# A change to a kernel

A Trainium2 kernel in Tile. Each change is traced through the code before it is run; then its result is given, and at the end why.

## The inputs

From the reference program:

~~~python
kernel_name = 'mk_metaformer_d2_conv_nchw128_67af74'
~~~

The reference program's inputs, by name, type and shape:

~~~text
x: float32 [4, 128, 128, 128]
L0_conv_w_off: float32 [18, 128, 3, 3]
L0_conv_w_conv: float32 [128, 128, 3, 3]
L0_ffn_router_w: float32 [128, 8]
L0_ffn_router_b: float32 [8]
L0_ffn_expert_w: float32 [8, 128, 128]
L0_ffn_expert_b: float32 [8, 128]
L1_conv_alphas: float32 [128, 128]
L1_conv_betas: float32 [128, 128]
L1_ffn_gate_w: float32 [64, 128]
L1_ffn_gate_b: float32 [64]
L1_ffn_weight1: float32 [64, 129, 512]
L1_ffn_weight2: float32 [64, 513, 128]
~~~

## The kernel

This version passes the check below. Parts that the changes do not touch are left out, as marked.

~~~python
from contextlib import ExitStack
import concourse.bass as bass
import concourse.tile as tile
from concourse import mybir
from concourse.masks import make_identity
from concourse._compat import with_exitstack
F32 = mybir.dt.float32
I32 = mybir.dt.int32
U32 = mybir.dt.uint32
AF = mybir.ActivationFunctionType
ALU = mybir.AluOpType
AX = mybir.AxisListType
PSUM = bass.MemoryType.PSUM
DRAM = bass.MemoryType.DRAM
P = 128
NB = 4
# ... lines 17 to 20 left out
HID = 512
NJ = HID // P
TOPK = 8
KEPT = TOPK // 2
EC = 4
NC = E1 // EC
LATE = NB - 1
TAPS = 9
EPS_C = 1e-6
EPS_T = 1e-5
# ... lines 31 to 37 stand in the diff
    [("sT", 3, 2), ("xg", 1, 2)],
    [("x1T", 1, 3), ("x1T", 1, 3), ("x1T", 1, 3), ("x1", 1, 4)],
    [("x1", 1, 4), ("x1", 1, 4), ("x1", 1, 4), ("x2", 1, 2)],
    [("x2", 1, 2), ("lq", 1, 2), ("lq", 1, 2), ("xn1", 1, 1)],
# ... lines 42 to 48 stand in the diff
FILL = "fill"
DONE = "done"
class InOrder:
    def __init__(self, tc, engine):
        self.tc, self.engine = tc, engine
    def __getattr__(self, name):
        issue = getattr(self.engine, name)
        def issued(*args, **kwargs):
# ... lines 57 to 64 left out
class Turns:
    def __init__(self):
        self.slot = 0
        self.hop = 1
# ... lines 69 to 71 left out
    def start(self, job, wait=0, later=False):
        self.jobs.append([job, self.slot + wait, False, later])
    def resume(self, one):
# ... lines 75 to 78 left out
        one[2] = what is FILL
        one[1] = self.slot + (0 if one[2] else what)
        return True
    def steps(self):
        ready = self.jobs[:]
        while ready:
            ready = [one for one in ready if one[1] <= self.slot and not one[2] and self.resume(one)]
    def fill(self):
        self.filled[self.slot] = self.filled.get(self.slot, 0) + 1
    def fills(self, spare):
        for one in sorted(self.jobs, key=lambda one: one[3]):
            while one[2]:
                taken = sum(self.filled.get(self.slot - i, 0) for i in range(self.hop))
                if taken + spare >= BANKS or self.filled.get(self.slot, 0) + 2 >= BANKS:
                    return
                self.fill()
                if not self.resume(one):
                    break
def row_groups():
    groups = []
    for g in range(31):
        y, z = 1 + 2 * g, 126 - 2 * g
        groups.append(([y, y + 1, z, z + 1], [3, 2, 1, 0], [(0, y, 2), (2, z, 2)]))
    groups.append(([63, 64, 65, 0], [2, 1, 0, 3], [(0, 63, 3), (3, 0, 1)]))
    return groups
def runs_of(runs, first, step):
    if len({n for _, _, n in runs}) > 1:
        return [(slice(s, s + n), first(y, n)) for s, y, n in runs]
    (_, y, n), (_, z, _) = runs
    ap = first(y, n)
    dims = list(ap.ap)
    return [
        (
            slice(0, 2 * n),
            bass.AP(ap.tensor, ap.offset, [dims[0], [(z - y) * step, 2]] + dims[1:]),
# ... lines 114 to 116 left out
def metaformer_kernel(
    ctx: ExitStack,
    tc: tile.TileContext,
    x: bass.AP,
    w_off: bass.AP,
    w_conv: bass.AP,
    router_w: bass.AP,
    router_b: bass.AP,
    expert_w: bass.AP,
    expert_b: bass.AP,
    alphas: bass.AP,
    gate_w: bass.AP,
    gate_b: bass.AP,
    weight1: bass.AP,
    weight2: bass.AP,
    out: bass.AP,
):
    nc = tc.nc
    out_cm = out.rearrange("b c h w -> b c (h w)")
    const = ctx.enter_context(tc.tile_pool(name="const", bufs=1))
    dram = ctx.enter_context(tc.tile_pool(name="dram", bufs=1, space=DRAM))
# ... lines 138 to 152 left out
    index = [const.tile([P, KEPT], I32, name=f"index{b}") for b in range(NB)]
    val = [const.tile([P, KEPT], F32, name=f"val{b}") for b in range(NB)]
    with ExitStack() as main:
        wts = main.enter_context(tc.tile_pool(name="wts", bufs=1))
        phase_a, sampling = (main.enter_context(ExitStack()) for _ in range(2))
        pa = phase_a.enter_context(tc.tile_pool(name="pa", bufs=2, side="right"))
        pt = phase_a.enter_context(tc.tile_pool(name="pt", bufs=1, side="right"))
        pb = main.enter_context(tc.tile_pool(name="pb", bufs=2))
        pw = sampling.enter_context(tc.tile_pool(name="pw", bufs=2))
        pg = sampling.enter_context(tc.tile_pool(name="pg", bufs=AHEAD))
        p_x = main.enter_context(tc.tile_pool(name="p_x", bufs=BANKS, space=PSUM))
        p_s = main.enter_context(tc.tile_pool(name="p_s", bufs=1, space=PSUM))
        tabs = main.enter_context(tc.tile_pool(name="tabs", bufs=2, space=DRAM))
        def bank(shape, name):
            return p_x.tile(shape, F32, name=name, tag="bank")
# ... lines 168 to 192 stand in the diff
                    bufs=3 * P // CB // 2,
                )
            def load(self, t):
                self.xc[t] = pa.tile([P, RB, P], F32, name="xc", tag="xc")
                eng.sync.dma_start(
# ... lines 198 to 211 stand in the diff
            for q in (P // CB // 2 - 1 - i, P // CB // 2 + i):
                first.rooms[q] = first.room(q)
        first.load(0)
        first.load(1)
        woff_sb = wts.tile([P, 3, P // 2], F32, name="woff_sb")
        nc.vector.memset(woff_sb, 0.0)
        nc.sync.dma_start(out=woff_sb[:, :, 0 : 6 * TAPS], in_=w_off)
        wconv_sb = wts.tile([P, TAPS, P], F32, name="wconv_sb")
        nc.sync.dma_start(out=wconv_sb, in_=w_conv)
        rw_sb = wts.tile([P, E0], F32, name="rw_sb")
        nc.sync.dma_start(out=rw_sb, in_=router_w)
        rb_bc = wts.tile([P, E0], F32, name="rb_bc")
        nc.sync.dma_start(out=rb_bc, in_=router_b.unsqueeze(0).to_broadcast([P, E0]))
        ew_sb = wts.tile([P, E0, P], F32, name="ew_sb")
        nc.sync.dma_start(out=ew_sb, in_=expert_w.rearrange("e d c -> d e c"))
        eb_sb = wts.tile([4 * E0, 4, P], F32, name="eb_sb")
# ... lines 228 to 230 left out
        zeros = wts.tile([P, 2 * P], F32, name="zeros")
        nc.vector.memset(zeros, 0.0)
        pads = [wts.tile([P, 4, P + 2], F32, name=f"pad{i}") for i in range(4)]
        for pad in pads:
            nc.vector.memset(pad, 0.0)
        flat_pads = [pad.rearrange("p y x -> p (y x)")[:, 0:HID].unsqueeze(1) for pad in pads]
        aT_sb = wts.tile([P, P], F32, name="aT_sb")
        nc.sync.dma_start(out=aT_sb, in_=alphas)
        gwT_sb = wts.tile([P, 2 * E1], F32, name="gwT_sb")
        gb_sb = wts.tile([P, 1], F32, name="gb_sb")
        for h in range(2):
            nc.sync.dma_start(out=gwT_sb[:, h * E1 : (h + 1) * E1], in_=gate_w)
            nc.sync.dma_start(out=gb_sb[h * E1 : (h + 1) * E1], in_=gate_b.unsqueeze(1))
        flip = wts.tile([P, P], F32, name="flip")
        nc.gpsimd.memset(flip, 0.0)
        for base in (0, -P):
            nc.gpsimd.affine_select(
                out=flip,
                in_=flip,
                compare_op=ALU.not_equal,
                fill=1.0,
                base=base,
# ... lines 253 to 258 stand in the diff
        by_i = wts.tile([P, CB, 3, 3], I32, name="by_i")
        nc.gpsimd.iota(by_i, pattern=[[1, CB], [1, 3], [0, 3]], base=0, channel_multiplier=0)
        by = wts.tile([P, CB, TAPS], F32, name="by")
        nc.vector.tensor_copy(by, by_i.rearrange("p y a b -> p y (a b)"))
        bx_i = wts.tile([P, 3, 3], I32, name="bx_i")
        nc.gpsimd.iota(bx_i, pattern=[[0, 3], [1, 3]], base=0, channel_multiplier=1)
        bx = wts.tile([P, TAPS], F32, name="bx")
        nc.vector.tensor_copy(bx, bx_i.rearrange("p a b -> p (a b)"))
        e_i = wts.tile([P, E0], I32, name="e_i")
        nc.gpsimd.iota(e_i, pattern=[[1, E0]], base=0, channel_multiplier=0)
        e_f = wts.tile([P, E0], F32, name="e_f")
# ... lines 270 to 281 left out
        def scales(pool, mv, n, eps, tag):
# ... lines 283 to 288 left out
            eng.vector.scalar_tensor_tensor(nb, mv[:, :, 0], -1.0, r, ALU.mult, ALU.mult)
            return r, nb
        def normalise(src, dst, n, rn):
            r, nb = rn
            for i in range(n):
                eng.scalar.activation(
                    dst(i), src(i), AF.Identity, bias=nb[:, i : i + 1], scale=r[:, i : i + 1]
                )
        def transposes(src, n, by=None):
            tr = bank([P, n, P], "tr")
            for i in range(n):
                if by is None:
                    eng.tensor.transpose(tr[:, i, :], src(i), ident)
                else:
                    eng.tensor.matmul(
                        tr[:, i, :], lhsT=src(i), rhs=by, is_transpose=True, start=True, stop=True
                    )
            return tr
        centre = wts.tile([P, P], F32, name="centre")
        eng.vector.tensor_scalar(centre, ident, -1.0 / P, None, ALU.add)
        for w in [rw_sb] + [ew_sb[:, 4 * h : 4 * h + 4, :] for h in range(2)]:
# ... lines 310 to 320 stand in the diff
            while len(padded) < 2:
                yield 1
            yield 1
            yield FILL
            po = bank([P, 4, P], "po")
            for k in range(3):
                for h in range(2):
                    eng.tensor.matmul(
                        po[h * P // 2 : (h + 1) * P // 2],
                        lhsT=woff_sb[:, k, :],
                        rhs=pads[(2 * t + h) % 4][:, :, k : k + P],
# ... lines 332 to 337 stand in the diff
            yield 1
            q, i0 = divmod(RB * t, CB)
            while im.offsets < t or im.placed < q - 1:
                yield 1
            im.offsets = t + 1
            yield FILL
            tr = bank([P, 4, 2, P // 2], "tr")
            for i in range(4):
                eng.tensor.transpose(
                    tr[:, i].rearrange("p h o -> p (h o)"), os[:, i, :], ident
                )
            yield turns.hop
            if i0 == 0:
                im.z[q] = pa.tile([P, CB + 2, 6 * TAPS], F32, name=f"z{im.b}_{q}", tag="z")
                if q == 0:
                    eng.vector.memset(im.z[q][:, 0, :], 0.0)
                else:
                    eng.scalar.copy(im.z[q - 1][:, CB + 1, :], tr[:, 0, 0, 0 : 6 * TAPS])
            eng.scalar.copy(
                im.z[q][:, 1 + i0 : 1 + i0 + RB, :].rearrange("p (h i) o -> p h i o", h=2),
                tr[:, :, :, 0 : 6 * TAPS].rearrange("p i h o -> p h i o"),
            )
            if i0 == 0 and q > 0:
                eng.scalar.copy(im.z[q][:, 0, :], im.z[q - 1][:, CB, :])
                turns.start(positions(im, q - 1), 1)
            if RB * t + RB == P:
                eng.vector.memset(im.z[q][:, CB + 1, :], 0.0)
                turns.start(positions(im, q), 1)
        def again(im, t):
# ... lines 367 to 402 stand in the diff
                for i in range(0, 4, 2):
                    yield from stats(pa, [raw[:, i + j, :] for j in range(2)], mv[:, i : i + 2], "a")
                    if i == 0 and turns.hop > 1:
                        yield 1
# ... lines 407 to 417 stand in the diff
                            ALU.mult,
# ... lines 419 to 436 stand in the diff
                yield turns.hop
# ... lines 438 to 468 stand in the diff
            yield 0
            eng.vector.tensor_copy(lo, li)
            yield 1
            eng.vector.tensor_tensor(up, lo, pos, ALU.is_gt)
            yield 0
            eng.vector.tensor_tensor(lo, lo, up, ALU.subtract)
# ... lines 475 to 485 stand in the diff
            rows = slice(q * CB, (q + 1) * CB)
            z = im.z.pop(q).rearrange("p y (a o) -> p y a o", a=3)
            off = pt.tile([P, CB, 2 * TAPS], F32, name="off", tag="off")
            eng.vector.tensor_tensor(off, z[:, 0:CB, 0, :], z[:, 1 : CB + 1, 1, :], ALU.add)
            yield 0
            eng.vector.tensor_tensor(off, off, z[:, 2 : CB + 2, 2, :], ALU.add)
            im.placed = q + 1
            yield 1
            off = off.rearrange("p y (k d) -> p y k d", d=2)
            py = pt.tile([P, CB, TAPS], F32, name="py", tag="py")
            eng.vector.scalar_tensor_tensor(
                py, by, float(q * CB), off[:, :, :, 0], ALU.add, ALU.add
            )
            px = pt.tile([P, CB, TAPS], F32, name="px", tag="px")
            eng.vector.tensor_tensor(
# ... lines 501 to 518 stand in the diff
            base = turns.slot
            im.left = P // RB + 1 + P // CB
            for t in range(P // RB + 1):
                while turns.slot < base + int(t * pitch):
                    yield 1
                turns.start(block(im, t))
        def later_offsets(im):
            for t in range(im.direct, P // RB):
                turns.start(again(im, t))
                yield SPACE
        class Group:
            def __init__(self, im, number, rows, minus, runs):
                self.im, self.b, self.number = im, im.b, number
                self.rows, self.minus, self.runs = rows, minus, runs
            def begin(self):
                self.xg = pb.tile([P, 4, P], F32, name="xg", tag="xg")
                for s, rows in runs_of(
                    self.runs,
                    lambda y, n: x[self.b, :, y : y + n, :].rearrange("c y x -> c (y x)"),
                    P,
                ):
# ... lines 540 to 555 stand in the diff
                    eng.tensor.matmul(sums, lhsT=ident, rhs=self.xg, start=True, stop=False)
                for i in range(3):
                    eng.tensor.matmul(
                        sums,
                        lhsT=wconv_sb[:, k0 + i, :],
                        rhs=sT[:, i],
                        start=False,
                        stop=(k0 + i + 1 == TAPS),
# ... lines 564 to 566 left out
                if k0 + 3 == TAPS:
                    yield turns.hop
                    yield from mixed(self)
        class Row:
            def __init__(self, group, s):
                self.group, self.s = group, s
                self.y = group.rows[s]
# ... lines 574 to 580 stand in the diff
                    k = self.k0 + i
                    eng.gpsimd.indirect_dma_start(
                        out=self.g[:, i].rearrange("p s c -> p (s c)"),
                        out_offset=None,
                        in_=self.row.group.im.table,
                        in_offset=bass.IndirectOffsetOnAxis(
# ... lines 587 to 617 stand in the diff
                if s == 0:
                    group.sT = pb.tile([P, 3, 4, P], F32, name="sT", tag="sT")
                eng.scalar.copy(group.sT[:, :, s, :], self.tr)
                if s == 3:
                    turns.start(group.convolved(self.k0, group.sT))
        exps = []
        def mixed(group):
            b, minus, runs = group.b, group.minus, group.runs
            x1T = pb.tile([P, 4, P], F32, name="x1T", tag="x1T", bufs=3)
            eng.scalar.copy(x1T, sums)
            yield 1
            yield FILL
            tr = transposes(lambda i: x1T[:, i, :], 4)
            yield turns.hop
            x1 = pb.tile([P, 4, P], F32, name="x1", tag="x1", bufs=4)
            eng.scalar.copy(x1, tr)
            yield 1
            mv = stats_tile(pb, 4, "b")
            for s in range(0, 4, 2):
                if s == 2:
                    yield 1
                yield from stats(pb, [x1[:, s + i, :] for i in range(2)], mv[:, s : s + 2], "b")
            yield FILL
            pl = bank([P, 4, E0], "pl")
# ... lines 642 to 646 left out
            yield turns.hop - 1
            eng.vector.reciprocal(rs, rs)
            yield 0
            rs_e = rs.unsqueeze(2).to_broadcast([P, 4, E0])
            lg = pb.tile([P, 4, E0], F32, name="lg", tag="lg")
            eng.vector.tensor_tensor(lg, pl, rs_e, ALU.mult)
            yield 0
            eng.vector.tensor_tensor(lg, lg, rb_bc.unsqueeze(1).to_broadcast([P, 4, E0]), ALU.add)
# ... lines 655 to 662 left out
            eng.vector.tensor_tensor(e2, m8[:, :, 1], m8[:, :, 0], ALU.subtract)
# ... lines 664 to 673 left out
            eng.vector.tensor_scalar(share[:, :, 0], e2, 1.0, None, ALU.add)
# ... lines 675 to 677 left out
            eng.vector.tensor_tensor(share[:, :, 1], e2, share[:, :, 0], ALU.mult)
            yield 0
            oh = pb.tile([P, 4, 2, E0], F32, name="oh", tag="oh")
            eng.vector.tensor_tensor(
                oh.rearrange("p s j e -> p (s j) e"),
                e_f.unsqueeze(1).to_broadcast([P, 8, E0]),
                ix.rearrange("p s j -> p (s j)").unsqueeze(2).to_broadcast([P, 8, E0]),
# ... lines 685 to 687 left out
            eng.vector.tensor_tensor(
                oh.rearrange("p s j e -> p (s j) e"),
                oh.rearrange("p s j e -> p (s j) e"),
                share.rearrange("p s j -> p (s j)").unsqueeze(2).to_broadcast([P, 8, E0]),
                ALU.mult,
# ... lines 693 to 695 left out
            eng.vector.tensor_tensor(gate, oh[:, :, 0, :], oh[:, :, 1, :], ALU.add)
            yield 0
            scaled = pb.tile([P, 4, E0], F32, name="scaled", tag="scaled")
            eng.vector.tensor_tensor(scaled, gate, rs_e, ALU.mult)
            yield 1
            yield FILL
            pg_t = bank([4 * E0, P], "pg_t")
            eng.tensor.transpose(pg_t, gate.rearrange("p s e -> p (s e)"), ident)
            yield turns.hop
            gT = pb.tile([4 * E0, P], F32, name="gT", tag="gT")
            eng.scalar.copy(gT, pg_t)
            yield 1
            filled = []
            def experts():
                for n in range(9):
                    yield FILL
                    pe = bank([P, 4, P], "pe")
# ... lines 713 to 720 left out
                    filled.append((turns.slot + turns.hop, pe))
# ... lines 722 to 726 left out
            for n in range(9):
                yield 1
                while added:
                    row = added.pop()
                    yield from stats(pb, [x1[:, row, :]], mv[:, row : row + 1], "c")
                while not filled or filled[0][0] > turns.slot:
                    yield 1
                pe = filled.pop(0)[1]
                if n == 0:
                    eng.vector.tensor_tensor(x1, x1, pe, ALU.add)
                    continue
                s, h = (n - 1) // 2, (n - 1) % 2
                if s % 2 and turns.hop == 1:
                    part = own.tile([P, 4, P], F32, name="part", tag="part", bufs=2)
                    for e in range(4):
                        eng.scalar.activation(
                            part[:, e, :],
                            pe[:, e, :],
                            AF.Copy,
                            scale=scaled[:, s, 4 * h + e : 4 * h + e + 1],
# ... lines 747 to 751 left out
                    ):
                        eng.gpsimd.tensor_tensor(to, to, by, ALU.add)
                    if h == 1:
                        added.append(s)
                    continue
                for e in range(4):
                    eng.vector.scalar_tensor_tensor(
# ... lines 759 to 762 left out
                        ALU.mult,
                        ALU.add,
# ... lines 765 to 770 left out
            yield from behind
            for row in added:
                yield from stats(pb, [x1[:, row, :]], mv[:, row : row + 1], "c")
            rn = yield from scales(pb, mv, 4, eps_c, "c")
            yield 1
            xn1 = pb.tile([P, 4, P], F32, name="xn1", tag="xn1", bufs=1)
            normalise(lambda i: x1[:, i, :], lambda i: xn1[:, i, :], 4, rn)
            yield 1
            yield FILL
            tr = transposes(lambda i: xn1[:, i, :], 4, by=flip)
            yield turns.hop
# ... lines 782 to 798 left out
            rn = yield from scales(pb, mv, 4, eps_t, "d")
# ... lines 800 to 806 left out
            tr = transposes(lambda i: tn2[:, i, :], 4)
# ... lines 808 to 834 left out
            last = group.number + 1 == len(groups)
# ... lines 836 to 839 left out
        def exponentials():
            while exps:
                logits, low, total, image = exps.pop(0)
# ... lines 843 to 845 left out
        def chosen(b):
# ... lines 847 to 856 left out
            place, row, top = small("place"), token[b], small("top")
# ... lines 858 to 906 left out
        known, pooled = set(), set()
        class Weights:
# ... lines 909 to 912 left out
            def load(self, upto):
                while self.loaded < min(upto, 2 * NC):
# ... lines 915 to 922 left out
                    rooms = self.room(i)
                    if not isinstance(rooms, list):
                        rooms = [rooms]
# ... lines 926 to 933 left out
        class Experts:
# ... lines 935 to 947 left out
            def start(self):
                turns.start(self.inputs(), later=True)
                turns.start(self.network(), later=True)
# ... lines 951 to 953 left out
            def taken(self, b):
# ... lines 955 to 970 left out
                rn = yield from scales(late, mv, KEPT, eps_t, "e")
# ... lines 972 to 1004 left out
                    same = late.tile([P, P, KEPT], F32, name="same", tag="two", bufs=3)
# ... lines 1006 to 1015 left out
            def network(self):
                m, weights, done = self.m, self.weights, self.done
                while not pooled.issuperset(self.bs):
                    yield 1
                def first_layer(c):
# ... lines 1021 to 1040 left out
                    tr = bank([P, NJ, EC, 32], "trh")
# ... lines 1042 to 1116 left out
            def give(self, b):
                tok, share = self.tok[b], self.share[b]
                yield FILL
                px = bank([P, P], "px")
# ... lines 1121 to 1148 left out
            def sent(self, tiles):
# ... lines 1150 to 1156 left out
                def turned(g, xt, ob, filled, done):
# ... lines 1158 to 1168 left out
                    done.append(g)
                ahead = None
                for n, (b, t) in enumerate(tiles):
# ... lines 1172 to 1178 left out
                    while len(filled) < 2:
                        yield 1
                    ahead = None
                    if n + 1 < len(tiles):
                        ahead = load(*tiles[n + 1])
                        if self.among and turns.hop == 1:
                            yield 2
                    while len(done) < 2:
# ... lines 1187 to 1189 left out
                    (eng.sync if self.among else eng.scalar).dma_start(
                        out=out_cm[b, :, t * RB * P : (t + 1) * RB * P],
                        in_=ob.rearrange("p i x -> p (i x)"),
                    )
                self.gone.append(len(tiles))
        class Ending(Experts):
            def network(self):
                weights, done = self.weights, self.done
                (b,) = self.bs
                while len(middle.gone) < middle.streams:
                    yield 1
                alone = [late.tile([P, NC // 2, EC, 32], F32, name="w", tag="w", bufs=4) for _ in range(2)]
                for z in alone:
                    eng.gpsimd.memset(z, 0.0)
                while b not in pooled:
                    yield 1
                for i, z in enumerate(alone):
# ... lines 1207 to 1209 left out
                    column = bass.AP(
                        column.tensor, column.offset, [column.ap[0], [EC * 32 + 1, h], [32, EC]]
# ... lines 1212 to 1219 left out
                for c in range(NC):
                    w1 = weights.tiles.pop(c)
# ... lines 1222 to 1229 left out
                    weights.load(c + 1 + self.depth)
                    yield 1
                hidden = late.tile([P, HID], F32, name="hidden", tag="two", bufs=3)
                eng.scalar.copy(hidden, sums.rearrange("p s c -> p (s c)"))
                yield FILL
                tr = bank([P, NJ, EC, 32], "trh")
                for j in range(NJ):
                    eng.tensor.transpose(
                        tr[:, j].rearrange("p e z -> p (e z)"),
# ... lines 1239 to 1241 left out
                yield turns.hop
                some = self.units[:, :, 0:E1]
                eng.vector.tensor_tensor(
                    some.rearrange("p j (c e) -> p j c e", e=EC),
                    tr[:, :, :, 0:NC].rearrange("p j e c -> p j c e"),
                    b1T.rearrange("p j (c e) -> p j c e", e=EC),
                    ALU.add,
# ... lines 1249 to 1251 left out
                def outputs(c):
                    po = bank([P, 4, P], "po2")
                    for i in range(4):
                        while NC + c + i not in weights.tiles:
                            yield 1
                        w2 = weights.tiles.pop(NC + c + i)
# ... lines 1258 to 1267 left out
                        weights.load(NC + c + i + 1 + self.depth)
                    yield 1
                    outs = late.tile([P, 4, P], F32, name="outs", tag="two", bufs=3)
                    eng.scalar.copy(outs, po)
                    yield 1
                    yield FILL
                    pt2 = bank([P, 4, EC, 32], "pt2")
# ... lines 1275 to 1278 left out
                    yield turns.hop
                    some = slice(c * EC, (c + 4) * EC)
                    for h in range(2):
                        eng.vector.tensor_tensor(
# ... lines 1283 to 1285 left out
                            ALU.add,
                        )
                    done.append(c)
# ... lines 1289 to 1291 left out
                while len(done) < 4:
                    yield 1
                turns.start(self.give(b), later=True)
                while len(done) < 5:
                    yield 1
                tiles = [(b, t) for t in range(P // RB)]
                for i in range(self.streams):
                    turns.start(self.sent(tiles[i :: self.streams]), later=True)
        groups = row_groups()
        orders = [groups[::-1]] + [groups] * (NB - 1)
        slots = len(groups) * 12
        total = NB * slots
        images = {0: first}
        first.border()
        turns.start(table_of(first, pitch=5))
        while turns.jobs:
# ... lines 1308 to 1310 left out
        def ahead():
            for i in range(OWN + 2):
                ending.weights.load(i + 1)
                yield 3
        def biases():
            for whole, bias, to, n in (
                (HID, weight1[:, P, :], b1T, NJ),
                (P, weight2[:, HID, :], b2T.unsqueeze(1), 1),
            ):
                rows = late.tile([E1, whole], F32, name="rows", tag="two", bufs=3)
                eng.sync.dma_start(out=rows, in_=bias)
                yield 3
                yield FILL
                pbt = bank([P, n, E1], "pbt")
                for j in range(n):
                    eng.tensor.transpose(
                        pbt[:, j, :],
                        rows.rearrange("e (p j) -> e j p", j=n)[:, j, :],
                        ident[:E1, :E1],
                    )
                yield turns.hop
                eng.vector.tensor_copy(to, pbt)
        def in_turn():
# ... lines 1334 to 1340 stand in the diff
                    four = [Row(group, s) for s in range(4)]
                    for k0 in range(0, TAPS, 3):
                        for row in four:
                            chunk = Chunk(row, k0)
                            chunk.gather()
                            yield chunk
        source = in_turn()
# ... lines 1348 to 1355 stand in the diff
            if n == 0:
                turns.start(later_offsets(first))
            lag = 0 if b else SPACE * (P // RB - AFTER + 2)
            if k == lag and b + 1 < NB:
                images[b + 1] = Image(b + 1)
# ... lines 1361 to 1375 stand in the diff
            turns.fills(0)
            if n == LATE * slots:
                phase_a.close()
                late = main.enter_context(tc.tile_pool(name="late", bufs=2, side="right"))
                b1T = late.tile([P, NJ, E1], F32, name="b1T", tag="b1T", bufs=1)
                b2T = late.tile([P, E1], F32, name="b2T", tag="b2T", bufs=1)
# ... lines 1382 to 1392 stand in the diff
                middle.weights.load(4)
                middle.start()
            if 0 <= n - 2 < total:
                chunk[n - 2] = None
            if 0 <= n and len(chunk) < total:
                chunk.append(next(source))
            n += 1
# ... lines 1400 to 1406 stand in the diff
                    [(late, f"{tile}{b}") for tile in ("tok", "share") for b in (1, 2)],
                    [flat(wconv_sb), flat(ew_sb)],
# ... lines 1409 to 1414 stand in the diff
                    if i == 1:
                        return [
                            pool.tile([P, 1, HID], F32, name="w", tag=tag, bufs=1)
                            for pool, tag in others[1]
                        ]
                    if i < 3:
                        return others[i]
                    return [
                        pb.tile([P, n, HID], F32, name="w", tag=tag, bufs=bufs)
                        for tag, n, bufs in LEFT[i - 3]
                    ]
                ending = Ending(range(LATE, NB), Weights(room), OWN + 2, 1)
                ending.part = lambda: own.tile([P, 2, HID], F32, name="w", tag="w")
                ending.streams = OWN // 2
# ... lines 1429 to 1431 left out
def kernel(**inputs):
    import numpy as np
    import concourse.bacc as bacc
    from concourse.bass_utils import run_bass_kernel_spmd
    w_off = inputs["L0_conv_w_off"].transpose(1, 3, 2, 0).reshape(P, 3, 6 * TAPS)
    w_conv = inputs["L0_conv_w_conv"].transpose(1, 2, 3, 0).reshape(P, TAPS, P)
# ... lines 1438 to 1453 left out
    for name, a in given.items():
        a = np.ascontiguousarray(a)
        arrays[f"in_{name}"] = a
        args.append(
            nc.dram_tensor(
                f"in_{name}", a.shape, mybir.dt.from_np(a.dtype), kind="ExternalInput"
            ).ap()
        )
    args.append(nc.dram_tensor("out_0", (NB, P, P, P), F32, kind="ExternalOutput").ap())
# ... lines 1463 to 1466 left out
~~~

## The check

Each version is built for the chip and then run in the instruction-level simulator with its race detector on. The run must end, and the outputs must be finite and agree with the reference within bounds. A version can fail by a data race, a semaphore race, a deadlock, NaN or inf, wrong values, a read of memory that it has not written, or a refusal by the build. The simulator fills memory that was never written with NaN and refuses most reads of bytes that still belong to an earlier tile. Tile gives a tile its slot at its first write; tiles of one tag take their slots in the order in which the code first writes them, while other ready work may be reordered; a deadlock over slots is found when the kernel is built. The race detector takes semaphore waits and drains, with what follows from them, as order. Queue order serves between TensorE's matmuls and transposes, except in the row-tile case below; on another engine it does not order a compute instruction's write after an earlier compute instruction's read, whatever the distance. It also counts as data races, when nothing orders them, two engines on one PSUM bank and 32-partition quadrant, reads included; two matmuls from different row tiles of one tiling mode into one bank and quadrant; and two Pool instructions in which different Q7 cores both read or both write the same 16 partitions, the cores being counted from each operand's start partition. A wait on an engine's compute instruction covers its earlier compute instructions. Most reads of SBUF or PSUM bytes last written under another tensor's name are refused, padding included.

## Change 1, to the kernel above

~~~diff
--- before.py
+++ after.py
@@ -31,7 +31,7 @@
 RB = 8
 CB = 16
 TW = P + 1
-TC = P + 2
+STEP = 4
 OWN = 9
 LEFT = (
     [("sT", 3, 2), ("xg", 1, 2)],
@@ -42,7 +42,7 @@
     [("xfT", 1, 1), ("tn2", 1, 1), ("tn2T", 1, 1), ("junk", 1, 1)],
 )
 AHEAD = 7
-BANKS = 6
+BANKS = 7
 AFTER = 11
 SPACE = 9
 BLOCK = 64
@@ -168,25 +168,24 @@
         eng = Engines(tc)
         turns = Turns()
         sums = p_s.tile([P, 4, P], F32, name="sums")
-        spread = p_s.tile([P, 2, 4, 4 * TAPS], F32, name="spread")
         class Image:
             def __init__(self, b):
                 self.b = b
-                self.table = tabs.tile([TW * TC, 2 * P], F32, name=f"table{b}", tag="table")
-                self.grid = self.table.rearrange("(i j) e -> i j e", j=TC)
+                self.table = tabs.tile([TW * TW, 4 * P], F32, name=f"table{b}", tag="table")
+                self.grid = self.table.rearrange("(i j) e -> i j e", j=TW)
                 self.index = pw.tile([P, P, TAPS], I32, name=f"index{b}", tag="index")
                 self.weight = {}
                 self.xc = {}
                 self.z = {}
                 self.tails = {}
                 self.read = self.normed = self.continued = self.sent = 0
-                self.offsets = self.placed = self.known = 0
+                self.offsets = self.placed = self.known = self.multiplied = 0
                 self.left = 0
                 self.direct = P // RB
                 self.rooms = {}
             def room(self, q):
                 return pw.tile(
-                    [P, CB, TAPS, 4],
+                    [P, CB, TAPS, 2],
                     F32,
                     name=f"weight{self.b}_{q}",
                     tag="weight",
@@ -198,14 +197,15 @@
                     out=self.xc[t], in_=x[self.b, :, t * RB : (t + 1) * RB, :]
                 )
             def border(self):
-                eng.sync.dma_start(
-                    out=self.grid[0:P, 0 : TC : TC - 1, :],
-                    in_=zeros.unsqueeze(1).to_broadcast([P, 2, 2 * P]),
-                )
-                eng.sync.dma_start(
-                    out=self.grid[P:TW, 0 : TC : TC - 1, :],
-                    in_=zeros[0:1].unsqueeze(1).to_broadcast([1, 2, 2 * P]),
-                )
+                for i, n in ((0, P), (P, 1)):
+                    eng.sync.dma_start(
+                        out=self.edge(i, n, 0),
+                        in_=zeros[0:n].rearrange("p (h c) -> p h c", h=2),
+                    )
+            def edge(self, i, n, which):
+                return self.grid[i : i + n, 0, :].rearrange("i (h w c) -> i h w c", h=2, w=2)[
+                    :, :, which, :
+                ]
         first = Image(0)
         first.direct = AFTER
         for i in range(P // CB // 2):
@@ -253,6 +253,18 @@
                 pattern=[[1, P]],
                 channel_multiplier=1,
             )
+        step = wts.tile([P, P], F32, name="step")
+        nc.gpsimd.memset(step, 0.0)
+        for base, fill in ((0, -1.0), (-1, 1.0)):
+            nc.gpsimd.affine_select(
+                out=step,
+                in_=step,
+                compare_op=ALU.not_equal,
+                fill=fill,
+                base=base,
+                pattern=[[-1, P]],
+                channel_multiplier=1,
+            )
         iota_i = pb.tile([P, RUNS * TOPK], I32, name="iota_i", tag="junk", bufs=1)
         nc.gpsimd.iota(iota_i, pattern=[[1, RUNS * TOPK]], base=0, channel_multiplier=0)
         nc.vector.tensor_copy(iota, iota_i)
@@ -310,11 +322,12 @@
             pw_c = bank(list(w.shape), "centred")
             eng.tensor.matmul(pw_c, lhsT=centre, rhs=w, start=True, stop=True)
             eng.scalar.copy(w, pw_c)
-        def padding(t, h, row, read, padded):
+        def padding(im, t, h, row, padded):
             yield FILL
             tr = transposes(row, 4)
-            read.append(h)
             yield turns.hop
+            while im.multiplied < t - 1:
+                yield 1
             eng.scalar.copy(pads[(2 * t + h) % 4][:, :, 1 : P + 1], tr)
             padded.append(h)
         def offsets(im, t, padded):
@@ -332,6 +345,7 @@
                         start=(k == 0),
                         stop=(k == 2),
                     )
+            im.multiplied = t + 1
             yield turns.hop
             os = pa.tile([P, 4, P], F32, name="os", tag="os", bufs=1)
             eng.scalar.copy(os, po)
@@ -367,36 +381,49 @@
             xc = pa.tile([P, RB, P], F32, name="xc", tag="xc")
             eng.sync.dma_start(
                 out=xc,
-                in_=im.grid[t * RB : (t + 1) * RB, 1 : P + 1, P : 2 * P].rearrange("i x c -> x i c"),
+                in_=im.grid[t * RB + 1 : (t + 1) * RB + 1, 1 : P + 1, 0:P].rearrange("i x c -> x i c"),
             )
             yield 2
             padded = []
             for h in range(2):
-                turns.start(padding(t, h, lambda i, h=h: xc[:, 4 * h + i, :], [], padded))
+                turns.start(padding(im, t, h, lambda i, h=h: xc[:, 4 * h + i, :], padded))
             yield from offsets(im, t, padded)
         def block(im, t):
-            while im.continued < t - 1 or im.sent < t - 1 or im.read < 2 * t:
+            while im.read < 2 * t or im.sent < 2 * t - 2:
                 yield 1
             last = t == P // RB
-            ent = pa.tile([P, RB + 1, P], F32, name=f"ent{im.b}_{t}", tag="ent")
-            if t == 0:
-                eng.vector.memset(ent[:, 0, :], 0.0)
-            if last:
-                eng.vector.memset(ent[:, 1, :], 0.0)
-            else:
+            if not last:
                 if t == 0 and 0 not in im.xc:
                     im.load(0)
                 xc = im.xc.pop(t)
                 if (t + 1) * RB < P and t + 1 not in im.xc:
                     im.load(t + 1)
-            im.tails[t] = ent[:, RB, :]
-            halves, padded = [], []
+            padded = []
+            def room(u):
+                while im.sent < u - 1:
+                    yield 1
+                return pa.tile([P, STEP + 1, 4, P], F32, name=f"ent{im.b}_{u}", tag="ent")
+            def stored(u, ent, n):
+                i0 = u * STEP
+                eng.sync.dma_start(
+                    out=im.grid[i0 : i0 + n, 1 : P + 1, :].rearrange("i x e -> x i e"),
+                    in_=ent[:, 0:n].rearrange("p i s c -> p i (s c)"),
+                )
+                for i in range(n):
+                    eng.sync.dma_start(
+                        out=im.edge(i0 + i, 1, 1),
+                        in_=ent[0:1, i, 0:4:2, :],
+                    )
+                im.sent = u + 1
             def half(h):
+                u = 2 * t + h
+                while im.normed < u - 1:
+                    yield 1
                 yield FILL
-                tr = transposes(lambda i: xc[:, 4 * h + i, :], 4)
+                tr = transposes(lambda i: xc[:, STEP * h + i, :], STEP)
                 im.read += 1
                 yield turns.hop
-                raw = pa.tile([P, 4, P], F32, name="raw", tag="raw")
+                raw = pa.tile([P, STEP, P], F32, name="raw", tag="raw")
                 eng.scalar.copy(raw, tr)
                 yield 1
                 mv = stats_tile(pa, 4, "a")
@@ -407,11 +434,13 @@
                 yield 1
                 rn = yield from scales(pa, mv, 4, eps_c, "a")
                 yield 1
+                ent = yield from room(u)
+                new = ent[:, 1 : STEP + 1]
                 if turns.hop == 1:
                     r, nb = rn
                     for i in range(1, 4, 2):
                         eng.vector.tensor_scalar(
-                            ent[:, 1 + 4 * h + i, :],
+                            new[:, i, 0, :],
                             raw[:, i, :],
                             r[:, i : i + 1],
                             nb[:, i : i + 1],
@@ -419,18 +448,34 @@
                             ALU.add,
                         )
                     even = r[:, 0:4:2], nb[:, 0:4:2]
-                    normalise(
-                        lambda i: raw[:, 2 * i, :], lambda i: ent[:, 1 + 4 * h + 2 * i, :], 2, even
-                    )
+                    normalise(lambda i: raw[:, 2 * i, :], lambda i: new[:, 2 * i, 0, :], 2, even)
                 else:
-                    normalise(
-                        lambda i: raw[:, i, :], lambda i: ent[:, 1 + 4 * h + i, :], 4, rn
-                    )
+                    normalise(lambda i: raw[:, i, :], lambda i: new[:, i, 0, :], 4, rn)
+                im.normed = u + 1
                 yield 1
                 if t < im.direct:
-                    yield from padding(t, h, lambda i: ent[:, 1 + 4 * h + i, :], halves, padded)
+                    turns.start(padding(im, t, h, lambda i: new[:, i, 0, :], padded))
+                yield FILL
+                beside = bank([P, STEP, P], "beside")
+                eng.tensor.matmul(beside, lhsT=step, rhs=new[:, :, 0, :], start=True, stop=True)
+                yield turns.hop
+                eng.scalar.copy(new[:, :, 1, :], beside)
+                yield 1
+                while im.continued < u:
+                    yield 1
+                free = eng.gpsimd if turns.hop == 1 else eng.vector
+                if u == 0:
+                    free.memset(ent[:, 0, 0:2, :], 0.0)
                 else:
-                    halves.append(h)
+                    free.tensor_copy(ent[:, 0, 0:2, :], im.tails.pop(u - 1))
+                im.tails[u] = ent[:, STEP, 0:2, :]
+                im.continued = u + 1
+                yield 0
+                free.tensor_tensor(
+                    ent[:, 0:STEP, 2:4, :], new[:, :, 0:2, :], ent[:, 0:STEP, 0:2, :], ALU.subtract
+                )
+                yield 1
+                stored(u, ent, STEP)
             if not last:
                 yield 1
                 turns.start(half(0))
@@ -438,31 +483,25 @@
                 turns.start(half(1))
                 if t < im.direct:
                     turns.start(offsets(im, t, padded))
-            while im.normed < t:
-                yield 1
-            if t > 0:
-                eng.scalar.copy(ent[:, 0, :], im.tails.pop(t - 1))
-                im.continued = t
-            while not last and len(halves) < 2:
-                yield 1
-            im.normed = t + 1
-            n = 1 if last else RB
-            i0 = t * RB
-            yield 1
-            pairs = ent[:, 0:2, :].rearrange("p i c -> p (i c)").unsqueeze(1)
-            pairs = bass.AP(
-                pairs.tensor, pairs.offset, [pairs.ap[0], [P, n], [1, 2 * P]]
-            )
-            eng.sync.dma_start(
-                out=im.grid[i0 : i0 + n, 1 : P + 1, :].rearrange("i x e -> x i e"), in_=pairs
-            )
-            im.sent = t + 1
+                while im.sent < 2 * t + 2:
+                    yield 1
+            else:
+                u = 2 * t
+                while im.continued < u:
+                    yield 1
+                ent = yield from room(u)
+                eng.scalar.copy(ent[:, 0, 0:2, :], im.tails.pop(u - 1))
+                yield 1
+                eng.scalar.mul(ent[:, 0, 2:4, :], ent[:, 0, 0:2, :], -1.0)
+                yield 1
+                while im.sent < u:
+                    yield 1
+                stored(u, ent, 1)
             im.left -= 1
-        def axis_of(pos, which):
+        def axis_of(pos, which, w):
             lo = pt.tile([P, CB, TAPS], F32, name=f"lo{which}", tag=f"lo{which}")
             li = pt.tile([P, CB, TAPS], I32, name=f"li{which}", tag="li")
             up = pt.tile([P, CB, TAPS], F32, name=f"up{which}", tag="up")
-            w = pt.tile([P, 2, CB, TAPS], F32, name=f"w{which}", tag=f"w{which}")
             eng.vector.tensor_scalar(pos, pos, 0.0, float(TW), ALU.max, ALU.min)
             yield 0
             eng.vector.tensor_copy(li, pos)
@@ -475,11 +514,9 @@
             yield 0
             eng.vector.tensor_scalar(lo, lo, float(TW - 1), None, ALU.min)
             yield 1
-            eng.vector.tensor_tensor(w[:, 1], pos, lo, ALU.subtract)
-            yield 0
-            eng.vector.tensor_scalar(w[:, 0], w[:, 1], -1.0, 1.0, ALU.mult, ALU.add)
-            yield 1
-            return lo, w
+            eng.vector.tensor_tensor(w, pos, lo, ALU.subtract)
+            yield 1
+            return lo
         def positions(im, q):
             while im.known < q:
                 yield 1
@@ -501,18 +538,13 @@
                 px, off[:, :, :, 1], bx.unsqueeze(1).to_broadcast([P, CB, TAPS]), ALU.add
             )
             yield 1
-            ylo, wy = yield from axis_of(py, "y")
-            xlo, wx = yield from axis_of(px, "x")
-            eng.vector.scalar_tensor_tensor(xlo, ylo, float(TC), xlo, ALU.mult, ALU.add)
+            weight = im.rooms.pop(q, None) or im.room(q)
+            ylo = yield from axis_of(py, "y", weight[:, :, :, 0])
+            xlo = yield from axis_of(px, "x", weight[:, :, :, 1])
+            eng.vector.scalar_tensor_tensor(xlo, ylo, float(TW), xlo, ALU.mult, ALU.add)
             yield 0
             eng.vector.tensor_copy(im.index[:, rows, :], xlo)
-            im.weight[q] = im.rooms.pop(q, None) or im.room(q)
-            for s in range(4):
-                if s % 2 == 0:
-                    yield 1
-                eng.vector.tensor_tensor(
-                    im.weight[q][:, :, :, s], wy[:, s % 2], wx[:, s // 2], ALU.mult
-                )
+            im.weight[q] = weight
             im.known = q + 1
             im.left -= 1
         def table_of(im, pitch):
@@ -540,16 +572,6 @@
                     eng.sync.dma_start(
                         out=self.xg[:, s, :].rearrange("p s x -> p (s x)"), in_=rows
                     )
-            def weights(self, parity):
-                self.w = spread[:, parity]
-                for s, y, n in self.runs:
-                    while n:
-                        c = min(n, CB - y % CB)
-                        w = self.im.weight[y // CB][:, y % CB : y % CB + c]
-                        eng.scalar.copy(
-                            self.w[:, s : s + c], w.rearrange("p y k s -> p y (k s)")
-                        )
-                        s, y, n = s + c, y + c, n - c
             def convolved(self, k0, sT):
                 yield 1
                 if k0 == 0:
@@ -574,7 +596,6 @@
         class Chunk:
             def __init__(self, row, k0):
                 self.row, self.k0 = row, k0
-                self.shared = k0 > 0
             def gather(self):
                 self.g = pg.tile([P, 3, 4, P], F32, name="g", tag="g")
                 for i in range(3):
@@ -587,31 +608,37 @@
                             ap=self.row.group.im.index[:, self.row.y, k : k + 1], axis=0
                         ),
                     )
-            def weighted(self):
-                n = 2 if self.shared else 3
-                gf = self.g[:, 0:n].rearrange("p k s c -> p (k s) c")
-                w = self.row.group.w[:, self.row.s, 4 * self.k0 : 4 * (self.k0 + n)]
-                eng.vector.tensor_tensor(
-                    gf, gf, w.unsqueeze(2).to_broadcast(list(gf.shape)), ALU.mult
-                )
-            def weighted_too(self):
-                g, y = self.g[:, 2], self.row.y
-                w = self.row.group.im.weight[y // CB]
-                for v in range(4):
+            def weight(self, i, which):
+                y = self.row.y
+                return self.row.group.im.weight[y // CB][
+                    :, y % CB, self.k0 + i, which : which + 1
+                ]
+            def down(self):
+                for i in range(3):
+                    eng.vector.scalar_tensor_tensor(
+                        self.g[:, i, 0:2, :],
+                        self.g[:, i, 2:4, :],
+                        self.weight(i, 0),
+                        self.g[:, i, 0:2, :],
+                        ALU.mult,
+                        ALU.add,
+                    )
+            def beside(self):
+                for i in range(3):
                     eng.scalar.activation(
-                        g[:, v, :], g[:, v, :], AF.Copy, scale=w[:, y % CB, self.k0 + 2, v : v + 1]
+                        self.g[:, i, 1, :], self.g[:, i, 1, :], AF.Copy, scale=self.weight(i, 1)
                     )
             def summed(self):
                 self.tr = bank([P, 3, P], "trg")
                 for i in range(3):
-                    for v in range(4):
+                    for v in range(2):
                         eng.tensor.matmul(
                             self.tr[:, i, :],
                             lhsT=self.g[:, i, v, :],
                             rhs=ident,
                             is_transpose=True,
                             start=(v == 0),
-                            stop=(v == 3),
+                            stop=(v == 1),
                         )
             def moved(self):
                 group, s = self.row.group, self.row.s
@@ -1334,7 +1361,7 @@
             for b in range(NB):
                 for number, (rows_of, minus, runs) in enumerate(orders[b]):
                     im = images[b]
-                    if im.sent <= P // RB or not im.weight.keys() >= {y // CB for y in rows_of}:
+                    if im.sent <= P // STEP or not im.weight.keys() >= {y // CB for y in rows_of}:
                         raise ValueError("a table is late")
                     group = Group(images[b], number, rows_of, minus, runs)
                     group.begin()
@@ -1348,8 +1375,7 @@
         chunk = [next(source) for _ in range(AHEAD)]
         turns.hop = 2
         start = turns.slot + 2
-        chunk[0].row.group.weights(0)
-        n = -1
+        n = -2
         while n < total + 3 or turns.jobs:
             turns.slot = start + n
             b, k = divmod(n, slots)
@@ -1361,15 +1387,13 @@
                 images[b + 1].border()
                 pitch = (slots - AHEAD - BLOCK - lag) / (P // RB)
                 turns.start(table_of(images[b + 1], pitch))
-            if n + 1 < total:
-                chunk[n + 1].weighted()
+            if n + 2 < total:
+                chunk[n + 2].down()
             if 0 <= n - 2 < total:
                 chunk[n - 2].moved()
             turns.steps()
-            if n >= 0 and n + 3 < total and (n + 3) % 12 == 0:
-                chunk[n + 3].row.group.weights((n + 3) // 12 % 2)
-            if n + 1 < total and chunk[n + 1].shared:
-                chunk[n + 1].weighted_too()
+            if 0 <= n + 1 < total:
+                chunk[n + 1].beside()
             if 0 <= n < total:
                 chunk[n].summed()
                 turns.fill()
@@ -1382,11 +1406,12 @@
                 turns.start(biases(), later=True)
                 part = lambda: late.tile([P, 2, HID], F32, name="w", tag="w", bufs=4)
                 rooms = [[part(), part()], [part(), part()], flat_pads]
-                rooms.append([pw.tile([P, 2, HID], F32, name="w", tag="index")])
-                for _ in range(2):
-                    rooms[-1].append(
-                        pw.tile([P, 1, HID], F32, name="w", tag="weight", bufs=3 * P // CB // 2)
-                    )
+                rooms.append(
+                    [
+                        pw.tile([P, 2, HID], F32, name="w", tag="index"),
+                        late.tile([P, 2, HID], F32, name="w", tag="other", bufs=1),
+                    ]
+                )
                 middle = Experts(range(LATE), Weights(lambda i: rooms[i % 4]), 4, 2)
                 middle.part = part
                 middle.streams = 2
@@ -1400,7 +1425,7 @@
             if n == total + 2:
                 turns.hop = 1
                 sampling.close()
-                own = main.enter_context(tc.tile_pool(name="own", bufs=OWN))
+                own = main.enter_context(tc.tile_pool(name="own", bufs=OWN - 1))
                 flat = lambda w: w[:, 0:8, :].rearrange("p (n q) c -> p n (q c)", q=4)
                 others = [
                     flat_pads,
@@ -1409,6 +1434,11 @@
                 ]
                 def room(i):
                     i %= OWN + 3 + len(LEFT)
+                    if i == 0:
+                        return [
+                            pool.tile([P, 2, HID], F32, name="w", tag="other", bufs=1)
+                            for pool in (own, late)
+                        ]
                     if i < OWN:
                         return own.tile([P, EC, HID], F32, name="w", tag="w")
                     i -= OWN
~~~

### Trace

1. Hunks in order.
   - `TC` goes; `STEP = 4` comes; `BANKS` goes 6 to 7; the PSUM tile `spread` goes.
   - The table becomes `[TW*TW, 4*P]` and each `weight` tile halves to two values per tap. `border` and `edge` split grid column 0.
   - A constant `step` is built.
   - `padding` takes `im` and waits on `im.multiplied`, which `offsets` now sets. `again` reads rows plus one.
   - `block` works in units `u = 2t + h` with `ent` `[P, 5, 4, P]`, `room(u)`, `stored`, a matmul into bank `beside`, and a tail copy and subtraction on Pool or VectorE.
   - `axis_of` writes straight into the weight tile.
   - `Group.weights` goes. `down`, `beside` and a two-term `summed` replace the weighting. The main loop starts at `n = -2`.
   - The weight rooms gain tag `other`; `own` has `OWN - 1` bufs.

2. Is the table arithmetic right? `affine_select` puts -1 where p = j and +1 where p = j + 1, so the `beside` bank holds rhs[m+1] - rhs[m], and -rhs[127] at the edge. The subtraction gives slots 2:4 = next row - this row. Unit u stores `ent[:, 0:4]` to grid rows 4u..4u+3, and row 0 of unit 0 is zero. Unit 32 stores row 128 with its negative. Column 0 has slots 0 and 2 from `zeros`, and slots 1 and 3 from `ent[0:1, i, 0:4:2, :]`, which are pixel 0 and its row difference. The interpolation closes.

3. Are index and weights right? The largest index is 128*129 + 128 = 16640, which is 129*129 - 1. `down` makes slots 0:2 at the right height, `beside` scales slot 1 by the x weight, and `summed` adds the two transposes. A position of 129 gives weight 1 and value 0. The four operands sit in SBUF with a `[P,1]` scalar, which VectorE and ScalarE accept. `chunk[0]` gets `down` at n = -2 and `beside` at n = -1. Closed.

4. Is there space? PSUM holds 7 banks plus `sums`, which is 8. SBUF in phase A: weights 27648 to 13824, `wy` and `wx` 2304 less, `ent` 9216 to 20480, `step` 512 more: 4352 bytes less. Late: before, pw and pg held 79872 beside `late`. Now pw and pg hold 66048, plus 512 and 4096. After `sampling.close()`, own is 8*8192 + 4096 + 4096 = 73728, plus 512 and 4096 = 78336, still below 79872. It fits.

5. Can pads be overwritten early? `pads[(2t+h)%4]` was last read by the offsets matmuls of t-2. `while im.multiplied < t - 1` holds the copy until those are in the code, and the value is set after them. Image 1 starts at slot 63, while the last `again` of image 0 starts at slot 36. Closed.

6. Weight slots: 12 bufs. Image 1 takes 4 spare slots, then needs a fifth near slot 250; image 0 has finished q3 and q4 by about slot 108. Image 2 needs its eighth near 320, and image 1 has released q7, q1, q6 and q5 by 288. Closed.

7. Who guards the two `ent` slots? The removed code waited for `im.continued < t - 1` before a new `ent`, so the tail of t-2 had been copied. The new `room(u)` waits only for `im.sent < u - 1`. The tile u takes the slot of u-2. The readers of u-2 are its store and `im.tails.pop(u - 1)` executed by unit u-1, which reads `ent(u-2)[:, STEP, 0:2, :]`. The store is covered. Is the tail copy?

8. Slots by hand with `hop` = 2. `half(0)` starts, `yield turns.hop`, then `half(1)` starts 2 slots later. Both run the same yields. Let unit 2t normalise at slot a. It fills `beside` at a+1, ScalarE copies it at a+3, and the tail copy is at a+4. Unit 2t+1 normalises at a+2. Its `room` asks for `sent >= 2t`, met by the previous block, about 15 slots earlier. So the first write of ent(2t+1) at a+2 comes before the tail copy at a+4, which is the last reader of ent(2t-1).

9. Is that only a delay? In the first image `hop` is 1 and the copy is on Pool. The Pool work ahead of it belongs to stored units, so it can run while ScalarE waits. No cycle appears there.

10. With `hop` = 2, `free = eng.vector`. The normalise of 2t+1 is on ScalarE and waits for the VectorE tail copy. The Trainium skill's PSUM page states that ScalarE and VectorE queues are strict FIFO. The VectorE work of slots a+3 and a+4 stands before that copy if issue follows the code, as `InOrder` is named to make it; its body is left out. `mixed` does `eng.scalar.copy(x1, tr)`, `yield 1`, then VectorE `stats` of `x1`. When that ScalarE copy falls between a+2 and a+3, it sits behind the blocked normalise. The stats wait for it, and the tail copy waits behind the stats. The cycle is ScalarE normalise, tail copy, stats, `x1` copy.

11. Does the phase occur? Groups repeat every 12 slots and blocks about every 15.6 or 19.6, over 16 blocks in each of three images. `mixed` also has further ScalarE-to-VectorE edges, in the scales and the softmax. Some block should meet such an edge. ScalarE's `beside` for chunks also sits behind the normalise, so `summed` stops on TensorE as well.

12. Other places: `late` tag `other` is reused by ending room 0 after the middle weights, which must be consumed before `sampling.close()` anyway. `own` with 8 tiles serves four streams at two parts each, the ratio of the middle's 4 for 2. The part counts inside `sent` are left out.

13. Weighing: arithmetic, space, pads and weight slots close. The lost wait on `continued` leaves an `ent` slot needed before its last reader is in the code, with both engines in order at `hop` = 2. The expected first failure is a slot deadlock found at the build. It would be avoided only if the engines are not kept in code order or no phase coincides.

Verdict before the run: it deadlocks (chance of passing: 37 in 100).

### Result

The version deadlocked.

~~~text
DeadlockException: Deadlock detected!
Tile ent1_3_5555 (needed by I-5556, InstActivation from kernel.py::57) is waiting for a slot of tag 'ent' of pool 'pa' (bufs=2); all of that tag's slots are held by ent1_1_4834, ent1_2_5456.
Tile g_5592 (needed by I-5595, InstDMACopy from kernel.py::57) is waiting for a slot of tag 'g' (without tag= or offset=, a tile's tag is its name) of pool 'pg' (bufs=7); all of that tag's slots are held by g_5247, g_5286, g_5334, g_5383, g_5438, g_5486, g_5537.
If the tiles on a line above must be live at the same time, raise bufs= for their tag or give some of them another tag.
  line 1493, in kernel: with tile.TileContext(nc) as tc:
~~~

## Trying a fix

Steps 7 to 10 found it: `ent1_3` is written while `ent1_1` still awaits unit 2's tail copy, `ent1_2` holding the other of 2 slots. `g_5592` is likely collateral behind the blocked ScalarE. `room(u)` must also wait for `im.continued >= u`.

~~~diff
--- before.py
+++ after.py
@@ -401,5 +401,5 @@
             padded = []
             def room(u):
-                while im.sent < u - 1:
+                while im.sent < u - 1 or im.continued < u:
                     yield 1
                 return pa.tile([P, STEP + 1, 4, P], F32, name=f"ent{im.b}_{u}", tag="ent")
~~~

`continued` reaches u only after unit u-1 has issued its copy of the tail of u-2, so the first write of `ent` u now follows that reader in the code. Unit u-1 never waits for u, so no new circle arises. The second half of a block moves about 2 slots later at `hop` = 2, against a pitch of at least 15, which should still meet "a table is late". A fault hidden in the late weight rooms remains the main risk. Chance of passing: 70 in 100.

The patched version passed the check.

The run confirms that waiting for `im.continued >= u` removes the deadlock; the patched version was not run on a chip. It cures the fault by placing the first write of `ent` u after the previous unit's tail copy in the code, in the first image too. It gives up no overlap of those two, since with two slots that write had to wait for that copy in any case. The cause's "`ent1_3` is written" should read that its first write waits for a slot. Its "likely" for `g_5592` rests on the left-out body of `InOrder`, and no run tests that link.

## Why change 1 failed

By the check's text a tile gets its slot at its first write. Where engines are kept in code order, that write starts no slot cycle of its own if the last access to the tile that held the slot is already issued. A reader that comes later in the code is safe only if nothing that it waits for, its own queue included, waits for that write in turn. A store and a carry copy are separate readers, and a wait for one says nothing of the other. Before the change, `im.continued < t - 1` in `block` covered the copy and `im.sent < t - 1` the store.

On a chip. The build stops while the instructions are being ordered, so no program exists and nothing reaches a chip.

The trace in hindsight. The forecast of a slot deadlock was right, by the right cause. Steps 7 and 8 decided it, and their findings hold. Steps 10 and 11 rested on the left-out body of `InOrder` and on a guess that `mixed` supplies the blocking edge. The failing run settles that a cycle exists, and the patched version that the missing wait opened it, but neither shows which edge closed it. Step 11's remark that the chunk scaling also stops holds for chunks scaled after the normalise. It does not by itself explain the oldest held 'g' tile, whose scaling comes before it in the code. Step 9's claim that the first image is free of it agrees with a stop in image 1. Step 7's list of readers is incomplete: the unit's own `beside` matmul, its subtraction and the transposes in `padding` also read `ent`. This does not change its finding about the tail copy. Step 4's space total and step 12's slots are borne out in that the patched version passed as a whole.

To carry over. When a tile's contents are carried into the next unit, check that the wait before reusing its slot covers the carry copy as well as the store, or that nothing ahead of the copy can wait for the new first write, counting in slots where two units overlap on engines kept in code order.
